# A change to a kernel

A Trainium2 kernel in raw Bass. Each change is traced through the code before it is run; then its result is given, and at the end why.

## The inputs

From the reference program:

~~~python
kernel_name = 'mk_adaln_d1_jaxref_r8_b07b06'
~~~

The reference program's inputs, by name, type and shape:

~~~text
L0_attn_x: float32 [4, 1024, 128]
L0_attn_A_log: float32 [128, 16]
L0_attn_B_param: float32 [128, 16]
L0_attn_C_param: float32 [128, 16]
L0_attn_log_dt: float32 [128]
L0_attn_in_w: float32 [256, 128]
L0_attn_in_b: float32 [256]
L0_attn_out_w: float32 [128, 128]
L0_attn_out_b: float32 [128]
L0_attn_ln_g: float32 [128]
L0_attn_ln_b: float32 [128]
L0_ffn_W_proj: float32 [128, 128]
L0_ffn_b_proj: float32 [128]
L0_ffn_W_gate: float32 [128, 8]
L0_ffn_W1: float32 [8, 128, 512]
L0_ffn_b1: float32 [8, 512]
L0_ffn_ln1_g: float32 [8, 512]
L0_ffn_ln1_b: float32 [8, 512]
L0_ffn_W2: float32 [8, 512, 128]
L0_ffn_b2: float32 [8, 128]
L0_ffn_ln_g: float32 [128]
L0_ffn_ln_b: float32 [128]
L0_c: float32 [4, 128]
L0_wmod: float32 [128, 768]
~~~

## The kernel

This version passes the check below. Parts that the changes do not touch are left out, as marked.

~~~python
import concourse.bass as bass
from concourse import mybir
from contextlib import ExitStack
FP32 = mybir.dt.float32
BF16 = mybir.dt.bfloat16
I32 = mybir.dt.int32
ALU = mybir.AluOpType
ACT = mybir.ActivationFunctionType
AX = mybir.AxisListType
P = 128
B, L, D = 4, 1024, 128
NS = 16
IC = L // P
NT = B * IC
HT = IC // 2
N = B * L
E, H = 8, 512
KC = H // P
CAPACITY = int(2.0 * N / E)
MAX_TILES = N // P + E - 1
QD = 32
JQ = P // QD
LN_EPS = 1e-5
LOG_LO = -18.420680743952367
PJ = D + E
HALVES = (slice(0, NT // 2), slice(NT // 2, NT))
OHC = 8
RANGES = ((0, 24), (24, 8))
LAG = 2
DVE_NORMS = 1
SPARE_BANK_UNITS = (5, 7)
RING = 3
AHEAD = 5
XRING = 3 * RING
TRING = 6
INSIDE = (3, 4, 5, 2, 0, 1, 6, 7)
SLOT = {k: INSIDE[k - TRING] if k >= TRING else k for k in INSIDE}
class Steps:
    def __init__(self, eng, sem):
        self.eng, self.sem, self.base, self.n = eng, sem, 0, 0
    def mark(self, ins):
        ins.then_inc(self.sem, 1)
        self.n += 1
        return self.now()
    def now(self):
        return self.base + self.n
    def settle(self, upto=None):
        self.eng.wait_ge(self.sem, self.now() if upto is None else upto)
    def enter(self, i, per):
        self.start, self.per = self.base + self.n, per
        self.base, self.n = self.start + i * per, 0
    def leave(self, rounds):
        assert self.n == self.per, (self.n, self.per)
        self.base, self.n = self.start + rounds * self.per, 0
def adaln_program(nc, x, A_log, B_param, C_param, log_dt, in_w, in_b, out_w, out_b, ln_g, ln_b,
                  W_proj, b_proj, W_gate, W1, b1, ln1_g, ln1_b, W2, b2, f_ln_g, f_ln_b, c, wmod, out):
    k_pad = nc.dram_tensor("k_pad", [D, 2 * P], FP32, kind="Internal").ap()
    la_rows = nc.dram_tensor("la_rows", [D, NS], FP32, kind="Internal").ap()
    rows = nc.dram_tensor("rows", [N, 3 * D], FP32, kind="Internal").ap()
    out_rows = out.rearrange("b l d -> (b l) d")
    ctx = ExitStack()
    with ctx:
        def sb(name, shape, dt=FP32):
            return ctx.enter_context(nc.sbuf_tensor(name, shape, dt))
        def sem(name):
            return ctx.enter_context(nc.semaphore(name))
        X = sb("X", [P, B, IC, D])
        Hh = sb("Hh", [P, B, IC, D])
        U = sb("U", [P, IC, B, D])
        Z = sb("Z", [P, IC, B, D])
        BIG = sb("BIG", [P, TRING * 4 * JQ * P])
        T = BIG[:, :].rearrange("p (s g j r) -> p s g j r", s=TRING, g=4, j=JQ)
# ... lines 73 to 75 left out
        V = sb("V", [P, QD, P])
        Wst = sb("Wst", [P, (D + 1) * NS])
        XF = U[:, :, :, :].rearrange("p a b d -> p (a b) d")
        KN = BIG[:, 0:NS * P].rearrange("p (n l) -> p n l", n=NS)
        NR = sb("NR", [P, IC, D])
        NTt = sb("NTt", [P, IC, P])
        YT2 = V[:, 0:IC, :]
        YS = sb("YS", [P, 2, 4, P])
        St = sb("St", [P, IC, QD, B])
        Stmp = sb("Stmp", [P, QD, B])
        MOD = sb("MOD", [P, 2, B, D])
        misc = sb("misc", [P, 2 * B + E])
        GT2 = YS[:, 1]
        GL = sb("GL", [P, B, D])
        GLB = sb("GLB", [P, B, D])
        GT = GL[:]
# ... lines 92 to 97 left out
        AL = sb("AL", [P, NS])
        BP = sb("BP", [P, NS])
        CP = sb("CP", [P, NS])
        LD = sb("LD", [P, 1])
        EA = sb("EA", [P, NS])
        DT = sb("DT", [P, 1])
        LA32 = sb("LA32", [P, QD])
        CB32 = sb("CB32", [P, QD])
        LAT = sb("LAT", [P, QD])
        CBT = sb("CBT", [P, QD])
        AQ = sb("AQ", [P, QD])
        KP = sb("KP", [P, 2 * P])
# ... lines 110 to 130 left out
        WPG = sb("WPG", [P, PJ])
        WPB = sb("WPB", [P, B, PJ])
        row_in = sb("row_in", [P, 2 * D])
        in_bias = sb("in_bias", [1, 2 * D])
        row_out = sb("row_out", [3, D])
        row_pj = sb("row_pj", [3, PJ])
        row_pb = sb("row_pb", [3, B * PJ])
        part_out = sb("part_out", [3, D], BF16)
        part_pb = sb("part_pb", [3, B * PJ], BF16)
        below = sb("below", [3, 2])
        gb1 = sb("gb1", [QD, 2, P])
# ... lines 142 to 148 left out
        BR = BIG[0:3, 2 * E * H:2 * E * H + (E * H + E * D) // 2].bitcast(BF16)
# ... lines 150 to 159 left out
        LG = flat_w[:, 0:NT * E].rearrange("p (t e) -> p t e", e=E)
        top = sb("top", [P, NT])
        flat_r = V[:, IC:IC + 12].rearrange("p g r -> p (g r)")
        RA = flat_r[:, 0:NT * E].rearrange("p (t e) -> p t e", e=E)
        def by_expert(slot, k):
            at = NT * E * (1 + slot) + RANGES[k][0] * E
            return flat_r[:, at:at + RANGES[k][1] * E].rearrange("p (e t) -> p e t", e=E)
        tot, inc, pos, sel = ([by_expert(slot, k) for k in range(2)] for slot in range(4))
        Mb = sb("Mb", [P, NT, E], BF16)
        erev = sb("erev", [P, E])
        k128 = sb("k128", [P, IC])
        seg = [sb(f"seg{k}", [P, E, n]) for k, (_, n) in enumerate(RANGES)]
        cmpk = flat_w[:, 1024:1024 + E * IC].rearrange("p (e i) -> p e i", e=E)
        nte = sb("nte", [P, E])
        tend = sb("tend", [P, E])
        tbeg = sb("tbeg", [P, E])
        one8 = sb("one8", [P, E])
        place, drop, tilf, begin = (V[:, IC + 15, NT * q:NT * q + NT] for q in range(4))
        placei = sb("placei", [P, NT], I32)
        rowi = sb("rowi", [P, NT], I32)
        tili = sb("tili", [P, NT], I32)
        rowb = sb("rowb", [P, NT], BF16)
        tilb = sb("tilb", [P, NT], BF16)
        iota_b = sb("iota_b", [P, P], BF16)
        giota_b = sb("giota_b", [P, MAX_TILES], BF16)
        tiota_b = sb("tiota_b", [P, NT], BF16)
        giota = sb("giota", [P, MAX_TILES])
        flat_s = SBk[:].rearrange("p g j m -> p (g j m)")
        OR = flat_s[:, 0:NT * P // 2].bitcast(BF16).rearrange("p (t r) -> p t r", t=NT)
        OT = flat_s[:, NT * P // 2:NT * P // 2 + NT * 3 * MAX_TILES // 2].bitcast(BF16).rearrange(
            "p (t c g) -> p t c g", t=NT, c=3)
        gcmp = V[:, IC + 12:IC + 15].rearrange("p g r -> p (g r)")[:, 0:E * MAX_TILES].rearrange("p (e g) -> p e g", e=E)
        texp = sb("texp", [P, MAX_TILES + 3 * RING])
# ... lines 193 to 200 left out
        NH = flat_v[:, 0:RING * H].rearrange("p (u h) -> p u h", u=RING)
        AT = flat_v[:, RING * H:2 * RING * H].rearrange("p (u k q) -> p u k q", u=RING, k=KC)
        XG = flat_s[:, 0:XRING * 3 * D].rearrange("p (u d) -> p u d", u=XRING)
        XT = flat_v[:, 2 * RING * H + RING * D:2 * RING * (H + D)].rearrange("p (u d) -> p u d", u=RING)
        FO = flat_w[:, NT * E:NT * E + RING * D].rearrange("p (u d) -> p u d", u=RING)
# ... lines 206 to 209 left out
        PS = ctx.enter_context(nc.psum_tensor("PS", [P, 8, 512], FP32))
        MODP = PS[:, 6:8, :].rearrange("p k (a m d) -> p (k a) m d", a=2, m=2)
# ... lines 212 to 263 left out
        s_rx = sem("input_rstds_ready")
        s_vh = sem("modulated_variances_ready")
        s_rh = sem("modulated_rstds_ready")
        s_nb = sem("norm_shifts_ready")
        s_var1 = sem("hidden_variance_ready")
        s_rsd1 = sem("hidden_rstd_ready")
        s_n = sem("norm_rows_ready")
        s_tp = sem("rows_transposed")
        s_nt = sem("transposes_copied")
        s_uz = sem("in_products")
        s_uze = sem("in_products_used")
        s_sin = sem("chunk_inputs")
        s_st = sem("chunk_states_ready")
        s_sbd = [sem(f"block_states_ready{c2}") for c2 in range(2)]
        s_in = sem("conv_inside_done")
        s_y = sem("conv_bank_done")
        s_ys = sem("conv_bank_copied")
        s_yt = sem("conv_bank_transposed")
        s_yz = sem("gated_bank_ready")
        s_tp2 = sem("gated_rows_transposed")
        s_nt2 = sem("gated_transposes_copied")
        s_op = sem("out_products")
        s_tp3 = sem("norm2_rows_transposed")
        s_nt3 = sem("norm2_transposes_copied")
        s_pj = sem("projections")
        s_pje = sem("projections_copied")
        s_xf = sem("token_rows_in_dram")
        s_pre = sem("shifted_rows_in_result")
        s_w12 = sem("expert_weights_loaded")
        s_m = sem("assignment_ready")
        s_cnt = sem("counts_ready")
        s_row = sem("rows_ready")
        s_ott = sem("tile_onehots_by_tile")
        s_ot = sem("tile_onehots_ready")
        s_otp = sem("tile_onehots_by_row")
        s_oh = sem("slot_onehots_ready")
        s_ids = sem("slot_tokens")
        s_idx = sem("row_numbers_ready")
        s_te = sem("tile_experts_ready")
        s_g = [sem(f"rows_gathered{u}") for u in range(XRING)]
        s_xp = sem("gathered_transposed")
        s_xt = sem("gathered_transpose_copied")
        s_h = sem("hidden_ready")
        s_nh = sem("hidden_normed")
        s_hp = sem("hidden_transposed")
        s_a = sem("gelu_ready")
        s_o = sem("expert_out")
        s_fo = sem("expert_out_scaled")
        s_f = sem("expert_rows_ready")
        s_sc = [sem(f"rows_scattered{u}") for u in range(RING)]
        s_x1 = sem("x1_ready")
        s_nl = sem("last_x1_rows_normed")
        s_x1b = sem("x1_shifted")
        s_dve = sem("dve_steps")
        s_pool = sem("pool_steps")
        def mod_row(b, m):
            return MODP[:, bass.ds(b, 1), m, :].rearrange("p a d -> p (a d)")
        def pb_product(b):
            return PS[0:3, 0, 0:PJ] if b == B - 1 else PS[0:3, 1, 64 + b * PJ:64 + b * PJ + PJ]
        def proj_banks(q):
            at = 2 if q in SPARE_BANK_UNITS else 6
            return PS[:, at:at + 2, :]
        def bc(ap, shape):
            return ap.to_broadcast(shape)
        def row_onehots(c):
            return nc.vector.tensor_tensor(OR[:, OHC * c:OHC * c + OHC], bc(iota_b[:].unsqueeze(1), [P, OHC, P]),
                                     bc(rowb[:, OHC * c:OHC * c + OHC].unsqueeze(2), [P, OHC, P]), ALU.is_equal)
        block = ctx.enter_context(nc.Block())
        @block.sync
        def _(sp):
            with nc.allow_non_contiguous_dma("small vectors"):
                for dst, src in ((AL[:], A_log), (LD[:], log_dt.rearrange("(d a) -> d a", a=1))):
                    sp.dma_start(dst, src).then_inc(s_ssm, 16)
                sp.dma_start(X[:, 0], x[0].rearrange("(i p) d -> p i d", p=P)).then_inc(s_x0, 16)
                for dst, src in ((BP[:], B_param), (CP[:], C_param)):
                    sp.dma_start(dst, src).then_inc(s_bcp, 16)
                for dst, src in ((outw, out_w), (wpr[:], W_proj), (wgt[:], W_gate),
                                 (bpc[:], b_proj.rearrange("(d a) -> d a", a=1)),
                                 (row_out[:], bass.AP(tensor=out_b.tensor, offset=0, ap=[[0, 3], [1, D]])),
                                 (row_pj[:, 0:D], bass.AP(tensor=b_proj.tensor, offset=0, ap=[[0, 3], [1, D]]))):
                    sp.dma_start(dst, src).then_inc(s_w, 16)
                for b in range(1, B):
                    sp.dma_start(X[:, b], x[b].rearrange("(i p) d -> p i d", p=P)).then_inc(s_x, 16)
# ... lines 347 to 352 left out
            sp.dma_start(k_pad, KP[:]).then_inc(s_kd, 16)
            for dst, src in ((gb1[:, 0, :], ln1_g.rearrange("e (k p) -> (e k) p", p=P)),
                             (gb1[:, 1, :], ln1_b.rearrange("e (k p) -> (e k) p", p=P)),
                             (b1n[:], b1.rearrange("e (k p) -> (e k) p", p=P)), (b2n[:], b2)):
                sp.dma_start(dst, src).then_inc(s_e, 16)
            for m, src in enumerate((f_ln_g, f_ln_b)):
                sp.dma_start(lngb[:, m, :], bass.AP(tensor=src.tensor, offset=0, ap=[[0, P], [1, D]])
                             ).then_inc(s_bc, 16)
            def toeplitz(k):
                for j in range(JQ):
                    src = bass.AP(tensor=k_pad.tensor, offset=(QD * j + 4 * k) * 2 * P,
                                  ap=[[1, P], [2 * P, 4], [1, P]])
                    sp.dma_start(T[:, SLOT[k], :, j, :], src).then_inc(s_t[k], 16)
            sp.wait_ge(s_kd, 16)
            for k in INSIDE[:TRING]:
# ... lines 368 to 382 left out
            for b in range(B):
                for h in range(2):
# ... lines 385 to 389 left out
                    sp.dma_start(out[b, i * P:(i + HT) * P].rearrange("(i p) d -> p i d", p=P),
                                 Hh[:, b, i:i + HT]).then_inc(s_pre, 16)
                sp.wait_ge(s_pje, 2 * b + 2)
                sp.dma_start(rows[b * L:(b + 1) * L, 0:D].rearrange("(i p) d -> p i d", p=P),
                             XF[:, b * IC:(b + 1) * IC, :]).then_inc(s_xf, 16)
            sp.wait_ge(s_pre, 16 * 2 * B)
            for u in range(RING):
                sp.wait_ge(s_sc[u], 16 * (MAX_TILES // RING))
        @block.gpsimd
        def _(pool):
            g = nc.gpsimd
            step = Steps(pool, s_pool)
            def count_up(dst, n, base, per, channel):
                return g.iota(dst, pattern=[[per, n]], base=base, channel_multiplier=channel,
                              allow_small_or_imprecise_dtypes=True)
# ... lines 405 to 420 left out
            g.memset(ones3[:], 1.0).then_inc(s_one, 1)
            pool.wait_ge(s_iota, 1)
            pool.wait_ge(s_one, 1)
            pool.wait_ge(s_la, 2)
            def v_exponents(c):
                n = QD // 4
                g.tensor_tensor(V[:, c * n:c * n + n, :], bc(iota_d1[:].unsqueeze(1), [P, n, P]),
                                bc(LAT[:, c * n:c * n + n].unsqueeze(2), [P, n, P]), ALU.mult).then_inc(s_vl, 1)
            def rstd(w, h, ready, done, count):
                pool.wait_ge(ready, count)
                step.mark(g.tensor_scalar(ve[:, w, h, :], mv[:, w, h, :, 1], LN_EPS, None, ALU.add))
                step.settle()
                g.tensor_tensor(rs[:, w, h, :], ve[:, w, h, :], half[:, 0:HT], ALU.pow).then_inc(done, 1)
            def zero_states(q):
                n = QD // B
                g.memset(SBk[:, n * q:n * q + n].rearrange("p g j m -> p (g j m)"), 0.0).then_inc(s_sbz, 1)
            def norm_step(q, h):
                if q > 2:
                    pool.wait_ge(s_n, q - 2)
                rstd(1, 1 - h, s_vh, s_rh, q)
                rstd(0, 1 - h, s_vx, s_rx, q + 2)
            def kernel_factors(k):
                half_n = slice(8 * k, 8 * k + 8)
                step.mark(g.tensor_tensor(KN[:, half_n], KN[:, half_n],
                                          bc(CB32[:, half_n].unsqueeze(2), [P, 8, P]), ALU.mult))
            def kernel_sum(n):
                step.settle()
                step.mark(g.tensor_tensor(KN[:, 0:n], KN[:, 0:n], KN[:, n:2 * n], ALU.add))
            rstd(0, 0, s_vx, s_rx, 1)
            pool.wait_ge(s_cb, 1)
            pool.wait_ge(s_ke, 1)
            kernel_factors(0)
            rstd(0, 1, s_vx, s_rx, 2)
# ... lines 454 to 462 left out
            for q in range(4, 2 * B - 1):
                norm_step(q, q % 2)
                v_exponents(q - 4)
            pool.wait_ge(s_n, 5)
            rstd(1, 0, s_vh, s_rh, 2 * B - 1)
            zero_states(0)
            zero_states(1)
            pool.wait_ge(s_n, 6)
            rstd(1, 1, s_vh, s_rh, 2 * B)
            v_exponents(3)
            zero_states(2)
            zero_states(3)
            count_up(iota_b[:], P, 0, 1, 0)
            count_up(giota_b[:], MAX_TILES, 0, 1, 0)
            count_up(tiota_b[:], NT, 0, 1, 0)
            count_up(erev[:], E, E, -1, 0)
            count_up(k128[:], IC, 0, P, 0)
            count_up(giota[:], MAX_TILES, 0, 1, 0)
            g.memset(one8[:], 1.0)
            for k in range(2):
                step.mark(g.memset(seg[k][:], 1.0))
            step.settle()
            for k in range(2):
                g.memset(seg[k][:, :, 0:1], 0.0)
            g.affine_select(out=lower[:], in_=onesb[:], pattern=[[1, P]], compare_op=ALU.is_gt, fill=0.0,
                            base=0, channel_multiplier=-1).then_inc(s_one, 1)
            pool.wait_ge(s_gl, 1)
            for q in range(2 * B):
                if q >= 2:
                    pool.wait_ge(s_n, 2 * B + q - 1)
                pool.wait_ge(s_vh, 2 * B + q + 1)
                g.tensor_tensor(rs[:, 1, q % 2, :], ve[:, 1, q % 2, :], half[:, 0:HT], ALU.pow).then_inc(s_rh, 1)
                u, i = q // 2, HT * (q % 2)
                pool.wait_ge(s_x1, q + 1)
                if q == 2 * B - 1:
                    pool.wait_ge(s_nl, DVE_NORMS)
                g.tensor_tensor(Hh[:, u, i:i + HT], X[:, u, i:i + HT], bc(GLB[:, u:u + 1, :], [P, HT, D]),
                                ALU.add).then_inc(s_x1b, 1)
            for n, half_t in enumerate(HALVES):
                pool.wait_ge(s_ot, n + 1)
                g.tensor_tensor(OT[:, half_t, 1, :], OT[:, half_t, 0, :],
                                bc(tiota_b[:, half_t].unsqueeze(2), [P, NT // 2, MAX_TILES]),
                                ALU.mult).then_inc(s_ott, 1)
            pool.wait_ge(s_idx, 1)
            pool.wait_ge(s_xf, 16 * 4 * B)
            last_row = pool.alloc_register("last_row")
            pool.reg_mov(last_row, N - 1)
            last_row = pool.snap(last_row, donate=True, min_val=0, max_val=N - 1)
            def gather(t):
                u = t % XRING
                if t >= XRING:
                    pool.wait_ge(s_f, t - XRING + 1)
                pool.indirect_dma_start(out=XG[:, u, :], out_offset=None, in_=rows,
                                        in_offset=bass.IndirectOffsetOnAxis(ap=idgi[:, t:t + 1], axis=0),
                                        bounds_check=last_row, oob_is_err=False).then_inc(s_g[u], 16)
            def scatter(t):
                if t == 0:
                    pool.wait_ge(s_pre, 16 * 2 * B)
                pool.wait_ge(s_f, t + 1)
                pool.indirect_dma_start(out=out_rows, out_offset=bass.IndirectOffsetOnAxis(ap=idsi[:, t:t + 1], axis=0),
                                        in_=FO[:, t % RING, :], in_offset=None,
                                        bounds_check=last_row, oob_is_err=False).then_inc(s_sc[t % RING], 16)
            for t in range(AHEAD):
                gather(t)
            for t in range(MAX_TILES + RING + 1):
                if t < MAX_TILES + RING:
                    pool.wait_ge(s_var1, t + 1)
                    g.tensor_tensor(rs1[:, t % RING, :], ve1[:, t % RING, :], half[:, 0:2],
                                    ALU.pow).then_inc(s_rsd1, 1)
# ... lines 532 to 536 left out
        def _(act):
# ... lines 538 to 542 left out
            with nc.allow_non_contiguous_dma("small vectors"):
                for dst, src in ((lngc[:], ln_g.rearrange("(d a) -> d a", a=1)),
                                 (lnbc[:], ln_b.rearrange("(d a) -> d a", a=1)),
                                 (in_bias[:], in_b.rearrange("(a e) -> a e", a=1))):
                    act.dma_start(dst, src).then_inc(s_w1, 16)
            act.wait_ge(s_ssm, 32)
            a.activation(EA[:], AL[:], ACT.Exp)
# ... lines 550 to 559 left out
            act.wait_ge(s_w1, 48)
            a.copy(inwT[:], PS[:, 0, 0:2 * D]).then_inc(s_iwc, 1)
            a.activation(inwG[:], PS[:, 0, 0:2 * D], ACT.Copy, scale=lngc[:, 0:1]).then_inc(s_inw, 1)
            act.wait_ge(s_ptr, 1)
            a.copy(outwT[:], PS[:, 5, 0:D])
            a.copy(wprT, PS[:, 5, D:2 * D]).then_inc(s_etr, 1)
            act.wait_ge(s_rp, 1)
            a.copy(row_in[0:1, :], PS[0:1, 4, 0:2 * D]).then_inc(s_rc, 1)
            act.wait_ge(s_gp, 1)
            for m in range(2):
                last = a.copy(MOD[:, m].rearrange("p b d -> p (b d)"), PS[:, 2 + m, :])
            last.then_inc(s_me, 1)
            act.wait_ge(s_r1, 1)
            a.copy(misc[:], PS[:, 5, 256:256 + 2 * B + E])
            a.copy(row_pj[:, D:PJ], PS[0:3, 5, 272:280]).then_inc(s_msc, 1)
            def tiles(buf, b, h):
                return buf[:, bass.ds(b, 1), HT * h:HT * h + HT, :].rearrange("p a i d -> p (a i) d")
            def normed(src, b, h, before, turned, clear):
                q = 2 * b + h
                act.wait_ge(s_nb, before + q + 1)
                if clear:
                    act.wait_ge(turned, q - 1)
                for i in range(HT):
                    last = a.activation(NR[:, HT * h + i, :], tiles(src, b, h)[:, i, :], ACT.Identity,
                                        bias=nb[:, h, i:i + 1], scale=rs[:, 1, h, i:i + 1])
                last.then_inc(s_n, 1)
            def turned(b, h):
                act.wait_ge(s_tp, 2 * b + h + 1)
                a.copy(NTt[:, HT * h:HT * h + HT, :], PS[:, h, :]).then_inc(s_nt, 1)
            def split_uz(b, h):
                act.wait_ge(s_uz, 2 * b + h + 1)
                src = PS[:, 2 + 2 * h:4 + 2 * h, :].rearrange("p k (a c) -> p (k a) c", a=2)
                a.copy(U[:, HT * h:HT * h + HT, bass.ds(b, 1), :].rearrange("p i a d -> p (i a) d"), src[:, :, 0:D])
                a.activation(Z[:, HT * h:HT * h + HT, bass.ds(b, 1), :].rearrange("p i a d -> p (i a) d"),
                             src[:, :, D:2 * D], ACT.Silu).then_inc(s_uze, 1)
            normed(Hh, 0, 0, 0, s_tp, False)
            act.wait_ge(s_lb, 16)
# ... lines 597 to 610 left out
            act.wait_ge(s_ptr, 2)
            a.copy(gb1T[:].rearrange("p m e k -> p (m e k)"), PS[:, 2, 0:2 * QD]).then_inc(s_etr, 1)
            act.wait_ge(s_r2, 1)
            a.copy(row_pb[:, 0:(B - 1) * PJ], PS[0:3, 1, 64:64 + (B - 1) * PJ])
            a.copy(row_pb[:, (B - 1) * PJ:], pb_product(B - 1)).then_inc(s_r2c, 1)
            act.wait_ge(s_vl, 4)
            a.activation(V[:], V[:], ACT.Exp).then_inc(s_v, 1)
            act.wait_ge(s_sbz, B)
            def block_states(c2):
                act.wait_ge(s_st, c2 + 1)
                half_g = slice(16 * c2, 16 * c2 + 16)
                for j in (2, 3):
                    a.copy(SBk[QD * j:QD * j + QD, half_g, j, :].rearrange("p g (i b) -> p i g b", b=B),
                           St[QD * j:QD * j + QD, :, half_g]).then_inc(s_sbd[c2], 1)
            block_states(0)
            for k in range(8):
                act.wait_ge(s_y, k + 1)
                if k >= 2:
                    act.wait_ge(s_yt, k - 1)
                dst = YS[:, k % 2, :, P - 1:P]
                dst = bass.AP(tensor=dst.tensor, offset=dst.offset, ap=[*dst.ap[:-1], [-1, P]])
                a.copy(dst, PS[:, k, :].rearrange("p (g q) -> p g q", g=4)).then_inc(s_ys, 1)
                if k == 1:
                    block_states(1)
            def gated(q):
                h = q % 2
                act.wait_ge(s_tp2, q + 1)
                if q >= 2:
                    act.wait_ge(s_op, q - 1)
                a.copy(YT2[:, HT * h:HT * h + HT, :], PS[:, h, :]).then_inc(s_nt2, 1)
            def projected(q):
                act.wait_ge(s_pj, q + 1)
                src = proj_banks(q).rearrange("p k (a c) -> p (k a) c", a=2)
                a.copy(XF[:, HT * q:HT * q + HT, :], src[:, :, 0:D])
                a.copy(LG[:, HT * q:HT * q + HT, :], src[:, :, D:PJ]).then_inc(s_pje, 1)
            def turned2(q):
                h = q % 2
                act.wait_ge(s_tp3, q + 1)
                a.copy(NTt[:, HT * h:HT * h + HT, :], PS[:, 4 + h, :]).then_inc(s_nt3, 1)
            gated(0)
            for q in range(2 * B + LAG + 1):
                n = q - LAG
                if q + 1 < 2 * B:
                    gated(q + 1)
                if 0 <= n < 2 * B - DVE_NORMS:
                    normed(X, n // 2, n % 2, 2 * B, s_tp3, n >= 2)
                early = 2 * B - DVE_NORMS <= n < 2 * B
                if early:
                    turned2(n)
                if n >= 1:
                    projected(n - 1)
                if 0 <= n < 2 * B and not early:
                    turned2(n)
            for n, half_t in enumerate(HALVES):
                act.wait_ge(s_ot, n + 1)
                a.activation(OT[:, half_t, 2, :], OT[:, half_t, 0, :], ACT.Identity,
                             scale=part[:, 0:1]).then_inc(s_otp, 1)
            def copy_xt(t, u, first):
                act.wait_ge(s_xp, t + 1)
                if not first:
                    act.wait_ge(s_h, t - RING + 1)
                a.copy(XT[:, u, :], PS[:, 4, 0:P]).then_inc(s_xt, 1)
            def gelu(t, u, first):
                e = act.value_load(texpi[0:1, bass.ds(t, 1)], min_val=0, max_val=E - 1)
                act.wait_ge(s_hp, t + 1)
                if not first:
                    act.wait_ge(s_o, t - RING + 1)
                for k in range(KC):
                    a.activation(AT[:, u, k, :], PS[:, 3, P * k:P * k + P], ACT.Gelu,
                                 bias=gb1T[:, 1, bass.ds(e, 1), k],
                                 scale=gb1T[:, 0, bass.ds(e, 1), k]).then_inc(s_a, 1)
# ... lines 682 to 694 left out
        def _(dve):
# ... lines 696 to 725 left out
            def tiles(buf, b, h):
                return buf[:, bass.ds(b, 1), HT * h:HT * h + HT, :].rearrange("p a i d -> p (a i) d")
            def row_stats(src, w, h):
                c = 4 * w + 2 * h
                v.memset(tick[:, c:c + 1], 0.0)
                for i in range(HT):
                    last = v.bn_stats(st[:, w, h, i, :], src[:, i, :])
                return last
            def row_means(w, h):
                c = 4 * w + 2 * h + 1
                v.memset(tick[:, c:c + 1], 0.0)
                for i in range(HT):
                    last = v.bn_aggr(mv[:, w, h, i, :], st[:, w, h, i, :])
                return last
            def shifts(h):
                return v.scalar_tensor_tensor(nb[:, h, :], mv[:, 1, h, :, 0], -1.0, rs[:, 1, h, :],
                                              ALU.mult, ALU.mult)
            def modulate(b, h, first=False, last=False):
# ... lines 744 to 747 left out
                if not last:
                    sums_x = step.mark(row_stats(tiles(X, b + h, o), 0, o))
                src, dst = tiles(X, b, h), tiles(Hh, b, h)
                ca1, sa = mod_row(b, 1), mod_row(b, 0)
                dve.wait_ge(s_vx, q + 1)
                for i in range(HT):
                    ins = v.scalar_tensor_tensor(dst[:, i, :], src[:, i, :], mv[:, 0, h, i, 0:1], ca1,
                                                 ALU.subtract, ALU.mult)
                scaled = step.mark(ins)
# ... lines 757 to 770 left out
            def three_parts(row, part_row, tmp):
                for m in range(2):
                    step.mark(v.tensor_copy(tmp, row))
                    step.settle()
                    step.mark(v.scalar_tensor_tensor(row, tmp, below[:, m:m + 1], row, ALU.mult, ALU.add))
                    step.settle()
                return v.tensor_copy(part_row, row)
# ... lines 778 to 798 left out
            step.mark(v.tensor_copy(WPG[:, 0:D], wpr[:]))
            step.mark(v.tensor_copy(WPG[:, D:PJ], misc[:, 2 * B:2 * B + E]))
            step.settle()
            for b in range(B):
# ... lines 803 to 830 left out
            for c2 in range(2):
                dve.wait_ge(s_sin, c2 + 1)
                half_g = slice(16 * c2, 16 * c2 + 16)
                sin = PS[:, 6 + c2, :].rearrange("p (g i b) -> p i g b", i=IC, b=B)
                S, decay, tmp = St[:, :, half_g], bc(AQ[:, half_g].unsqueeze(2), [P, 16, B]), Stmp[:, half_g]
                step.mark(v.tensor_copy(S[:, 1], sin[:, 0]))
                step.settle()
# ... lines 838 to 842 left out
                S = S.rearrange("p i g b -> p g i b")
                v.tensor_tensor(S, S, bc(CBT[:, half_g].unsqueeze(2).unsqueeze(3), [P, 16, IC, B]),
                                ALU.mult).then_inc(s_st, 1)
                dve.wait_ge(s_st, c2 + 1)
# ... lines 847 to 852 left out
            for k in range(8):
                if k == 3:
                    dve.wait_ge(s_r2c, 1)
                    step.mark(v.tensor_tensor(row_pb[:].rearrange("p (b e) -> p b e", b=B),
                                              row_pb[:].rearrange("p (b e) -> p b e", b=B),
                                              bc(row_pj[:].unsqueeze(1), [3, B, PJ]), ALU.add))
                    step.settle()
                    three_parts(row_pb[:], part_pb[:], part_pb[:]).then_inc(s_r2e, 1)
                dve.wait_ge(s_yt, k + 1)
                zk = Z[:].rearrange("p i b (j g) -> p g j (i b)", g=QD)[:, 4 * k:4 * k + 4]
                src = PS[:, k, :].rearrange("p (g j m) -> p g j m", g=4, j=JQ)
                for g4 in range(4):
                    last = v.tensor_tensor(zk[:, g4], src[:, g4], zk[:, g4], ALU.mult)
                last.then_inc(s_yz, 1)
            def mixer_step(q, shift_earlier=True):
# ... lines 868 to 875 left out
                step.mark(v.tensor_tensor(ps, ps, bc(MOD[:, 0, b:b + 1, :], [P, HT, D]), ALU.mult))
                if q:
                    dve.wait_ge(s_rh, 2 * B + q)
                    shifts(1 - h).then_inc(s_nb, 1)
                step.settle()
                v.tensor_tensor(xb, ps, xb, ALU.add).then_inc(s_x1, 1)
                dve.wait_ge(s_x1, q + 1)
                step.mark(row_stats(xb, 1, h))
                step.settle()
                step.mark(row_means(1, h))
                step.settle()
                v.tensor_scalar(ve[:, 1, h, :], mv[:, 1, h, :, 1], LN_EPS, None, ALU.add).then_inc(s_vh, 1)
            def normed_here(q):
                h = q % 2
                dve.wait_ge(s_rh, 2 * B + q + 1)
                dve.wait_ge(s_tp3, q - 1)
                for i in range(HT):
                    last = v.tensor_scalar(NR[:, HT * h + i, :], X[:, q // 2, HT * h + i, :],
                                           mv[:, 1, h, i, 0:1], rs[:, 1, h, i:i + 1], ALU.subtract, ALU.mult)
                last.then_inc(s_nl, 1)
            for q in range(2 * B):
                mixer_step(q)
            normed_here(2 * B - 1)
            def assign(k):
                a, n = RANGES[k]
                rng, wide = slice(a, a + n), [P, n, E]
                dve.wait_ge(s_pje, (a + n) // HT)
                step.mark(v.tensor_reduce(top[:, rng], LG[:, rng], AX.X, ALU.max))
                step.settle()
                step.mark(v.tensor_tensor(RA[:, rng], LG[:, rng], bc(top[:, rng].unsqueeze(2), wide), ALU.is_equal))
                step.settle()
                step.mark(v.tensor_tensor(RA[:, rng], RA[:, rng], bc(erev[:].unsqueeze(1), wide), ALU.mult))
                step.settle()
                step.mark(v.tensor_reduce(top[:, rng], RA[:, rng], AX.X, ALU.max))
                step.settle()
                v.tensor_tensor(Mb[:, rng], bc(erev[:].unsqueeze(1), wide), bc(top[:, rng].unsqueeze(2), wide),
                                ALU.is_equal).then_inc(s_m, 1)
            def flat(ap):
                return ap.rearrange("p e t -> p (e t)")
            def running_counts(k):
                a, n = RANGES[k]
                dve.wait_ge(s_cnt, k + 1)
                totals = PS[:, 2 * k + 1, 0:n * E].rearrange("p (t e) -> p e t", e=E)
                step.mark(v.tensor_copy(tot[k], totals))
                step.settle()
                if k:
                    step.mark(v.tensor_tensor(tot[1][:, :, 0:1], tot[1][:, :, 0:1],
                                              inc[0][:, :, RANGES[0][1] - 1:RANGES[0][1]], ALU.add))
                    step.settle()
                step.mark(v.tensor_tensor_scan(flat(inc[k]), flat(seg[k][:]), flat(tot[k]), 0.0, ALU.mult, ALU.add))
                step.settle()
            def places(k):
                a, n = RANGES[k]
                rng = slice(a, a + n)
                totals, rank = (PS[:, 2 * k + q, 0:n * E].rearrange("p (t e) -> p e t", e=E) for q in (1, 0))
                step.mark(v.tensor_tensor(pos[k], inc[k], totals, ALU.subtract))
                step.settle()
                step.mark(v.tensor_tensor(pos[k], pos[k], rank, ALU.add))
                step.settle()
                step.mark(v.tensor_tensor(sel[k], pos[k], Mb[:, rng].rearrange("p t e -> p e t"), ALU.mult))
                step.settle()
                step.mark(v.tensor_reduce(place[:, rng], sel[k].rearrange("p e t -> p t e"), AX.X, ALU.add))
                step.settle()
                step.mark(v.tensor_copy(placei[:, rng], place[:, rng]))
                step.mark(v.tensor_scalar(drop[:, rng], place[:, rng], float(CAPACITY), float(2 * NT),
                                          ALU.is_ge, ALU.mult))
                step.settle()
                step.mark(v.tensor_scalar(rowi[:, rng], placei[:, rng], P - 1, None, ALU.bitwise_and))
                step.mark(v.tensor_scalar(tili[:, rng], placei[:, rng], 7, None, ALU.arith_shift_right))
                step.settle()
                v.tensor_copy(rowb[:, rng], rowi[:, rng]).then_inc(s_row, 1)
                step.mark(v.tensor_copy(tilf[:, rng], tili[:, rng]))
            step.mark(v.memset(texp[:], 0.0))
            assign(0)
            running_counts(0)
            places(0)
            dve.wait_ge(s_row, 1)
            row_onehots(0).then_inc(s_oh, 1)
            assign(1)
            row_onehots(1).then_inc(s_oh, 1)
            running_counts(1)
            step.mark(v.tensor_scalar(nte[:], inc[1][:, :, RANGES[1][1] - 1], float(CAPACITY), None, ALU.min))
            step.settle()
            step.mark(v.tensor_tensor(cmpk, bc(nte[:].unsqueeze(2), [P, E, IC]), bc(k128[:].unsqueeze(1), [P, E, IC]),
                                      ALU.is_gt))
            step.settle()
            step.mark(v.tensor_reduce(nte[:], cmpk, AX.X, ALU.add))
            step.settle()
            step.mark(v.tensor_tensor_scan(tend[:], one8[:], nte[:], 0.0, ALU.mult, ALU.add))
            step.settle()
            step.mark(v.tensor_tensor(tbeg[:], tend[:], nte[:], ALU.subtract))
            step.settle()
            step.mark(v.tensor_tensor(RA, Mb[:], bc(tbeg[:].unsqueeze(1), [P, NT, E]), ALU.mult))
            places(1)
            step.mark(v.tensor_reduce(begin, RA, AX.X, ALU.add))
            step.settle()
            step.mark(v.tensor_tensor(tilf, tilf, drop, ALU.add))
            step.settle()
            step.mark(v.tensor_tensor(tilb[:], tilf, begin, ALU.add))
            step.settle()
            wide = [P, NT // 2, MAX_TILES]
            for half_t in HALVES:
                v.tensor_tensor(OT[:, half_t, 0, :], bc(giota_b[:].unsqueeze(1), wide),
                                bc(tilb[:, half_t].unsqueeze(2), wide), ALU.is_equal).then_inc(s_ot, 1)
            dve.wait_ge(s_row, 2)
            for c4 in range(2, NT // OHC):
                row_onehots(c4).then_inc(s_oh, 1)
            step.mark(v.tensor_tensor(gcmp, bc(giota[:].unsqueeze(1), [P, E, MAX_TILES]),
                                      bc(tend[:].unsqueeze(2), [P, E, MAX_TILES]), ALU.is_ge))
            step.settle()
            step.mark(v.tensor_reduce(texp[:, 1:1 + MAX_TILES], gcmp.rearrange("p e g -> p g e"), AX.X, ALU.add))
            step.settle()
            step.mark(v.tensor_scalar(texp[:], texp[:], float(E - 1), None, ALU.min))
            step.settle()
            rounds3 = texp[:].rearrange("p (i c) -> p i c", c=RING)
            for c3 in range(4):
                v.tensor_copy(texpr[:, :, RING * c3:RING * c3 + RING], rounds3[:, c3:c3 + MAX_TILES // RING])
            v.tensor_copy(texpi[:], texp[:, 1:1 + MAX_TILES]).then_inc(s_te, 1)
            dve.wait_ge(s_ids, 1)
            step.mark(v.tensor_copy(idf.rearrange("p c g -> p (c g)"), PS[:, 5, 0:3 * MAX_TILES]))
            step.settle()
            step.mark(v.tensor_scalar(idg, idf[:, 1, :], float(P), None, ALU.mult))
            step.mark(v.tensor_scalar(ids, idf[:, 0, :], -float(2 * N), float(2 * N), ALU.mult, ALU.add))
            step.settle()
            step.mark(v.tensor_tensor(idg, idg, idf[:, 2, :], ALU.add))
            step.settle()
            step.mark(v.tensor_tensor(ids, ids, idg, ALU.add))
            step.mark(v.tensor_copy(idgi[:], idg))
            step.settle()
            v.tensor_copy(idsi[:], ids).then_inc(s_idx, 1)
            def expert_step(t, k, rounds=None):
                static = isinstance(t, int)
                u, w = k % RING, (k - 1) % RING
# ... lines 1009 to 1048 left out
            def rounds_at(t):
                done = (t - RING - 1) // RING
                return done if done > 0 else None
# ... lines 1052 to 1061 left out
        def _(pe):
            m = nc.tensor
            def fill(bank, rows, n):
                for _ in range(n):
                    m.matmul(PS[:, bank, :], ident[:], rows, start=True, stop=True)
# ... lines 1067 to 1078 left out
            m.transpose(PS[:, 0, D:2 * D], inw[:, 1, :], ident[:]).then_inc(s_iwt, 1)
            for k, col in enumerate((2, 5)):
                for b in range(B):
                    last = m.matmul(PS[:, 2 + k, b * D:b * D + D], bc(scT[:, b:b + 1], [P, P]), wm[:, col, :],
# ... lines 1083 to 1097 left out
            def rows_turn(h, q):
                pe.wait_ge(s_n, q + 1)
                for i in range(HT):
                    last = m.transpose(PS[:, h, P * i:P * i + P], NR[:, HT * h + i, :], ident[:])
                last.then_inc(s_tp, 1)
            def in_products(h, q, clear):
                if clear:
                    pe.wait_ge(s_uze, q - 1)
                for k in range(2):
                    m.matmul(PS[:, 2 + 2 * h + k, :].rearrange("p (a c) -> p a c", a=2), pick[:],
                             bc(row_in[:].unsqueeze(1), [P, 2, 2 * D]), start=True, stop=False, skip_group_check=True)
                pe.wait_ge(s_nt, q + 1)
                for i in range(HT):
                    dst = PS[:, 2 + 2 * h + i // 2, i % 2 * 256:i % 2 * 256 + 256]
                    last = m.matmul(dst, NTt[:, HT * h + i, :], inwG[:], start=False, stop=True, skip_group_check=True)
                last.then_inc(s_uz, 1)
# ... lines 1114 to 1134 left out
            def inside(k):
                pe.wait_ge(s_t[k], 16 * JQ)
                for g in range(4 * k, 4 * k + 4):
                    for j in range(JQ):
                        last = m.matmul(PS[QD * j:QD * j + QD, k, g % 4 * P:g % 4 * P + P], Um[:, :, QD * j + g],
                                 T[:, SLOT[k], g % 4, j, :], start=(g % 4 == 0), stop=False, skip_group_check=True)
                last.then_inc(s_in, 1)
# ... lines 1142 to 1153 left out
            def between(k):
                if k % 4 == 0:
                    pe.wait_ge(s_sbd[k // 4], JQ)
                for g in range(4 * k, 4 * k + 4):
                    last = m.matmul(PS[:, k, g % 4 * P:g % 4 * P + P], SBk[:, g].rearrange("p j m -> p (j m)"),
                                    V[:, g, :], start=False, stop=True, skip_group_check=True)
                last.then_inc(s_y, 1)
            def back(k):
                pe.wait_ge(s_ys, k + 1)
                for g in range(4):
                    last = m.transpose(PS[:, k, P * g:P * g + P], YS[:, k % 2, g, :], ident[:])
                last.then_inc(s_yt, 1)
# ... lines 1166 to 1179 left out
            def gated_turn(q):
                for i in range(HT):
                    last = m.transpose(PS[:, q % 2, P * i:P * i + P], Z[:, HT * (q % 2) + i, q // 2, :], ident[:])
                last.then_inc(s_tp2, 1)
            def gated_out(q):
# ... lines 1185 to 1189 left out
                m.matmul(PS[:, 2 + h, :].rearrange("p (i d) -> p i d", i=HT), ones3[:],
                         bc(part_out[:].unsqueeze(1), [3, HT, D]), start=True, stop=False, skip_group_check=True)
                pe.wait_ge(s_nt2, q + 1)
                for i in range(HT):
# ... lines 1194 to 1196 left out
            def rows_turn2(q):
                if q < 2 * B - DVE_NORMS:
                    pe.wait_ge(s_n, 2 * B + q + 1)
                else:
                    pe.wait_ge(s_nl, q - (2 * B - DVE_NORMS) + 1)
                for i in range(HT):
                    last = m.transpose(PS[:, 4 + q % 2, P * i:P * i + P], NR[:, HT * (q % 2) + i, :], ident[:])
                last.then_inc(s_tp3, 1)
            def project(q):
                b = q // 2
                if q in SPARE_BANK_UNITS:
                    pe.wait_ge(s_x1, 2 * B)
                same = [p for p in range(q) if (p in SPARE_BANK_UNITS) == (q in SPARE_BANK_UNITS)]
                if same:
                    pe.wait_ge(s_pje, same[-1] + 1)
                for k in range(2):
                    m.matmul(proj_banks(q)[:, k, :].rearrange("p (a c) -> p a c", a=2)[:, :, 0:PJ], ones3[:],
                             bc(part_pb[:, b * PJ:b * PJ + PJ].unsqueeze(1), [3, 2, PJ]), start=True, stop=False,
                             skip_group_check=True)
                pe.wait_ge(s_nt3, q + 1)
                for i in range(HT):
                    dst = proj_banks(q)[:, i // 2, i % 2 * 256:i % 2 * 256 + PJ]
                    last = m.matmul(dst, NTt[:, HT * (q % 2) + i, :], WPB[:, b, :], start=False, stop=True,
                                    skip_group_check=True)
                last.then_inc(s_pj, 1)
            def counts(k):
                a, n = RANGES[k]
                if k == 0:
                    pe.wait_ge(s_one, 2)
                pe.wait_ge(s_m, k + 1)
                mb = Mb[:, a:a + n].rearrange("p t e -> p (t e)")
                m.matmul(PS[:, 2 * k, 0:n * E], lower[:], mb, start=True, stop=True)
                m.matmul(PS[:, 2 * k + 1, 0:n * E], onesb[:], mb, start=True, stop=True).then_inc(s_cnt, 1)
            pe.wait_ge(s_yz, 1)
            fill(0, SBk[:, 0:QD // B].rearrange("p g j m -> p (g j m)")[:, 0:512], 2)
            pe.wait_ge(s_yz, 8)
            gated_turn(0)
            pe.wait_ge(s_po, 1)
            pe.wait_ge(s_r2e, 1)
            for q in range(2 * B + LAG + 1):
                n = q - LAG
                if q + 1 < 2 * B:
                    gated_turn(q + 1)
                if q < 2 * B:
                    gated_out(q)
                early = 2 * B - DVE_NORMS <= n < 2 * B
                if early:
                    rows_turn2(n)
                if n >= 1:
                    project(n - 1)
                if 0 <= n < 2 * B and not early:
                    rows_turn2(n)
                if n == 2 * B - 1:
                    counts(0)
            spare = MOD[:, 0].rearrange("p b d -> p (b d)")
            fill(4, spare, 2)
            counts(1)
            fill(4, spare, 8)
            for t in range(NT):
                if t % (NT // 2) == 0:
                    pe.wait_ge(s_otp, t // (NT // 2) + 1)
                    pe.wait_ge(s_ott, t // (NT // 2) + 1)
                if t % OHC == 0:
                    pe.wait_ge(s_oh, t // OHC + 1)
                last = m.matmul(PS[:, 5, 0:3 * MAX_TILES], OR[:, t, :], OT[:, t].rearrange("p c g -> p (c g)"),
                                start=(t == 0), stop=(t == NT - 1))
            last.then_inc(s_ids, 1)
            fill(4, spare, 6)
            def rows_in(t, k, rounds):
                pe.wait_ge(s_g[k], 16 * rounds)
                m.transpose(PS[:, 4, 0:P], XG[:, k, 0:D], ident[:]).then_inc(s_xp, 1)
            def experts(i, name):
                regs = [pe.alloc_register(f"experts_{name}{q}") for q in range(4 * RING)]
                pe.load(regs, texpr[0:1, bass.ds(i, 1), 0:4 * RING].rearrange("p a c -> p (a c)"))
                return [pe.snap(r, donate=True, min_val=0, max_val=E - 1) for r in regs]
            def up(t, u, e):
                pe.wait_ge(s_xt, t + 1)
                m.matmul(PS[:, u, :], XT[:, u, :], W1s[:, bass.ds(e, 1), :].rearrange("p a h -> p (a h)"),
                         start=True, stop=False)
                m.matmul(PS[:, u, :], ones3[:], BR1[:, bass.ds(e, 1), :].rearrange("p a h -> p (a h)"),
                         start=False, stop=True).then_inc(s_h, 1)
            def turn(t, u):
                pe.wait_ge(s_nh, t + 1)
                for k in range(KC):
                    last = m.transpose(PS[:, 3, P * k:P * k + P], NH[:, u, P * k:P * k + P], ident[:])
                last.then_inc(s_hp, 1)
            def down(t, u, e, first):
                dst = PS[:, 5 + u, 0:D]
                if not first:
                    pe.wait_ge(s_fo, t - RING + 1)
                for k in range(KC):
                    pe.wait_ge(s_a, KC * t + k + 1)
                    m.matmul(dst, AT[:, u, k, :], W2s[:, bass.ds(e, 1), k, :].rearrange("p a d -> p (a d)"),
                             start=(k == 0), stop=False)
                m.matmul(dst, ones3[:], BR2[:, bass.ds(e, 1), :].rearrange("p a d -> p (a d)"),
                         start=False, stop=True).then_inc(s_o, 1)
            def tile_step(t, k, c, e):
                static = isinstance(t, int)
                u, after = k % RING, (k + RING) % XRING
                if not static or t + 2 < MAX_TILES:
                    up(t + 2, (u + 2) % RING, e[k + RING])
                if not static or t + RING < MAX_TILES:
                    rows_in(t + RING, after, c + 1 + (k + RING) // XRING)
                if not static or t >= 1:
                    down(t - 1, (u - 1) % RING, e[k], static and t - 1 < RING)
                turn(t, u)
# ... lines 1303 to 1323 left out
_INS = ['L0_attn_x', 'L0_attn_A_log', 'L0_attn_B_param', 'L0_attn_C_param', 'L0_attn_log_dt', 'L0_attn_in_w',
# ... lines 1325 to 1327 left out
_OUTS = [((4, 1024, 128), 'float32')]
def kernel(**inputs):
# ... lines 1330 to 1335 left out
    for name in _INS:
        a = _np.ascontiguousarray(inputs[name])
        arrays[f"in_{name}_dram"] = a
        args.append(nc.dram_tensor(f"in_{name}_dram", a.shape, _mybir.dt.from_np(a.dtype), kind="ExternalInput").ap())
    for i, (shape, dtype) in enumerate(_OUTS):
        dt = _mybir.dt.from_np(_np.dtype(dtype))
        args.append(nc.dram_tensor(f"out_{i}_dram", shape, dt, kind="ExternalOutput").ap())
# ... lines 1343 to 1347 left out
~~~

## The check

Each version is built for the chip and then run in the instruction-level simulator with its race detector on. The run must end, and the outputs must be finite and agree with the reference within bounds. A version can fail by a data race, a semaphore race, a deadlock, NaN or inf, wrong values, a read of memory that it has not written, or a refusal by the build. The simulator fills memory that was never written with NaN and refuses most reads of bytes that still belong to an earlier tile.

## Change 1, to the kernel above

~~~diff
--- before.py
+++ after.py
@@ -287,6 +287,7 @@
         s_nt3 = sem("norm2_transposes_copied")
         s_pj = sem("projections")
         s_pje = sem("projections_copied")
+        s_lg = sem("logits_copied")
         s_xf = sem("token_rows_in_dram")
         s_pre = sem("shifted_rows_in_result")
         s_w12 = sem("expert_weights_loaded")
@@ -498,11 +499,6 @@
                     pool.wait_ge(s_nl, DVE_NORMS)
                 g.tensor_tensor(Hh[:, u, i:i + HT], X[:, u, i:i + HT], bc(GLB[:, u:u + 1, :], [P, HT, D]),
                                 ALU.add).then_inc(s_x1b, 1)
-            for n, half_t in enumerate(HALVES):
-                pool.wait_ge(s_ot, n + 1)
-                g.tensor_tensor(OT[:, half_t, 1, :], OT[:, half_t, 0, :],
-                                bc(tiota_b[:, half_t].unsqueeze(2), [P, NT // 2, MAX_TILES]),
-                                ALU.mult).then_inc(s_ott, 1)
             pool.wait_ge(s_idx, 1)
             pool.wait_ge(s_xf, 16 * 4 * B)
             last_row = pool.alloc_register("last_row")
@@ -641,8 +637,8 @@
             def projected(q):
                 act.wait_ge(s_pj, q + 1)
                 src = proj_banks(q).rearrange("p k (a c) -> p (k a) c", a=2)
-                a.copy(XF[:, HT * q:HT * q + HT, :], src[:, :, 0:D])
-                a.copy(LG[:, HT * q:HT * q + HT, :], src[:, :, D:PJ]).then_inc(s_pje, 1)
+                a.copy(LG[:, HT * q:HT * q + HT, :], src[:, :, D:PJ]).then_inc(s_lg, 1)
+                a.copy(XF[:, HT * q:HT * q + HT, :], src[:, :, 0:D]).then_inc(s_pje, 1)
             def turned2(q):
                 h = q % 2
                 act.wait_ge(s_tp3, q + 1)
@@ -899,7 +895,7 @@
             def assign(k):
                 a, n = RANGES[k]
                 rng, wide = slice(a, a + n), [P, n, E]
-                dve.wait_ge(s_pje, (a + n) // HT)
+                dve.wait_ge(s_lg, (a + n) // HT)
                 step.mark(v.tensor_reduce(top[:, rng], LG[:, rng], AX.X, ALU.max))
                 step.settle()
                 step.mark(v.tensor_tensor(RA[:, rng], LG[:, rng], bc(top[:, rng].unsqueeze(2), wide), ALU.is_equal))
@@ -949,10 +945,9 @@
             assign(0)
             running_counts(0)
             places(0)
+            assign(1)
             dve.wait_ge(s_row, 1)
             row_onehots(0).then_inc(s_oh, 1)
-            assign(1)
-            row_onehots(1).then_inc(s_oh, 1)
             running_counts(1)
             step.mark(v.tensor_scalar(nte[:], inc[1][:, :, RANGES[1][1] - 1], float(CAPACITY), None, ALU.min))
             step.settle()
@@ -974,12 +969,16 @@
             step.mark(v.tensor_tensor(tilb[:], tilf, begin, ALU.add))
             step.settle()
             wide = [P, NT // 2, MAX_TILES]
-            for half_t in HALVES:
+            for n, half_t in enumerate(HALVES):
                 v.tensor_tensor(OT[:, half_t, 0, :], bc(giota_b[:].unsqueeze(1), wide),
                                 bc(tilb[:, half_t].unsqueeze(2), wide), ALU.is_equal).then_inc(s_ot, 1)
-            dve.wait_ge(s_row, 2)
-            for c4 in range(2, NT // OHC):
-                row_onehots(c4).then_inc(s_oh, 1)
+                dve.wait_ge(s_row, n + 1)
+                row_onehots(1 + 2 * n).then_inc(s_oh, 1)
+                dve.wait_ge(s_ot, n + 1)
+                v.tensor_tensor(OT[:, half_t, 1, :], OT[:, half_t, 0, :],
+                                bc(tiota_b[:, half_t].unsqueeze(2), wide), ALU.mult).then_inc(s_ott, 1)
+                if n == 0:
+                    row_onehots(2).then_inc(s_oh, 1)
             step.mark(v.tensor_tensor(gcmp, bc(giota[:].unsqueeze(1), [P, E, MAX_TILES]),
                                       bc(tend[:].unsqueeze(2), [P, E, MAX_TILES]), ALU.is_ge))
             step.settle()
@@ -1224,6 +1223,8 @@
                 if k == 0:
                     pe.wait_ge(s_one, 2)
                 pe.wait_ge(s_m, k + 1)
+                if k == 1:
+                    pe.wait_ge(s_pje, 2 * B)
                 mb = Mb[:, a:a + n].rearrange("p t e -> p (t e)")
                 m.matmul(PS[:, 2 * k, 0:n * E], lower[:], mb, start=True, stop=True)
                 m.matmul(PS[:, 2 * k + 1, 0:n * E], onesb[:], mb, start=True, stop=True).then_inc(s_cnt, 1)
~~~

### Trace

1. The hunks in order.
 - A new semaphore `s_lg`.
 - The Pool loop that wrote `OT[:, half_t, 1, :]` and raised `s_ott` goes, with its `pool.wait_ge(s_ot, n + 1)`.
 - `projected` on ACT copies `LG` first (raising `s_lg`), then `XF` (raising `s_pje`); PSUM banks 6-7, or 2-3 for units 5 and 7.
 - `assign` on DVE waits on `s_lg` in place of `s_pje`.
 - `assign(1)` moves ahead of `row_onehots(0)`; `row_onehots(1)` moves later.
 - The DVE `HALVES` loop writes OT slots 0 and 1, raises `s_ot`, `s_oh` and `s_ott`, and holds the remaining `row_onehots` calls.
 - `counts(1)` on PE waits `s_pje` at `2 * B` before writing banks 2 and 3.

2. Swapped copies: does each consumer of `s_pje` still get what it needs? `sp.wait_ge(s_pje, 2 * b + 2)` guards a DMA reading XF, and the increment now sits on the XF copy itself. `project` waits `pe.wait_ge(s_pje, same[-1] + 1)` before overwriting proj banks, which needs both reads done. The LG copy precedes the XF copy on ACT, and the Trainium skill's PSUM page gives ScalarE a strict FIFO queue, so completion of the second covers the first. The old form relied on the same relation the other way round. Eight units give eight `s_pje` and eight `s_lg`, one increment per trip.

3. `assign`: `RANGES` is ((0,24),(24,8)) and `HT` is 4, so the waits are `s_lg` 6 and 8. Unit q fills LG tiles 4q to 4q+3, so 6 covers tiles 0-23 and 8 covers 24-31. ACT may be writing LG tiles 24-31 while `assign(0)` reads 0-23; the bytes are disjoint.

4. What else did the old `s_pje` wait order for DVE? After `s_lg` 8, ACT may still be reading banks 2 and 3 for XF of unit 7. What touches those banks next? `counts(1)` writes `PS[:, 2]` and `PS[:, 3]`. Its trigger `s_m` 2 now comes only from LG, so without a guard PE could write while ACT reads. The added `if k == 1: pe.wait_ge(s_pje, 2 * B)` needs the eighth XF copy. That closes it.
 `counts(0)` writes banks 0 and 1, while the proj banks are 6-7 and 2-3. Its `s_m` 1 follows `s_lg` 6, and any XF copy still running reads other banks. Earlier users of banks 0 and 1 are `gated` copies, ahead of those projections on ACT's FIFO queue.
 DVE reads banks 0 and 1 in `places(0)` and banks 2 and 3 only after `s_cnt` 2, which follows PE's `s_pje` 8.

5. Could the reordering of `assign(1)` deadlock? It waits `s_lg` 8, needing PE `project(7)`. PE issues `counts(0)` in the trip n = 7 and `project(7)` at n = 8. `counts(0)` needs `s_m` 1 from `assign(0)`, which needs `s_lg` 6 from `project(5)` at n = 6. `project(7)` waits `s_x1` 8, `s_pje` 6 and `s_nt3` 8; the s_nt3 chain needs `s_nl`, raised by `normed_here` before `assign(0)`. None needs `s_oh`, whose first wait is in the t loop after `counts(1)`. `counts(1)` needs `s_m` 2, from `assign(1)`, and `s_pje` 8, from ACT, whose later OT loop waits on `s_ot` only after all projections. The chain has no cycle.

6. `assign(1)` between `places(0)` and `row_onehots(0)`: does it clobber anything live? It writes `top[24:32]`, `RA[24:32]` and `Mb[24:32]`. `places(0)` used ranges 0:24 plus `inc`, `pos` and `sel`, which lie past RA in `flat_r` because `by_expert` starts at `NT * E * (1 + slot)`. `rowb[0:24]` is covered by `dve.wait_ge(s_row, 1)` before `row_onehots(0)`. Later, DVE reads all of `Mb` for RA; that is after `s_cnt` 2, which PE raised after `s_m` 2. No `step.mark` was added or removed, so settle counts stay consistent.

7. The `HALVES` loop by hand. Before it, the `tilb` write is marked and settled.
 - n = 0: OT slot 0 tiles 0-15, `s_ot` 1; wait `s_row` 1; `row_onehots(1)` raises `s_oh` to 2; wait `s_ot` 1; slot 1 multiply, `s_ott` 1; `row_onehots(2)`, `s_oh` 3.
 - n = 1: slot 0 tiles 16-31, `s_ot` 2; wait `s_row` 2; `row_onehots(1 + 2)` raises `s_oh` to 4; wait `s_ot` 2; slot 1, `s_ott` 2.
 Chunks thus come in order 0, 1, 2, 3, matching PE's `s_oh, t // OHC + 1` at t = 0, 8, 16, 24. Chunks 1 and 2 read `rowb[8:24]`, inside range 0, under `s_row` 1. Chunk 3 reads `rowb[24:32]`, written in `places(1)` under `s_row` 2.
 PE at t = 0 needs `s_ott` 1 and `s_otp` 1, and at t = 16 needs 2 and 2. ACT supplies `s_otp` from `s_ot` alone. All increments of `s_ot`, `s_oh` and `s_ott` come from one engine's stream, so each wait value has one meaning.

8. The same-engine read after write on slot 0: the vector page warns that the DRAIN does not make it safe. The multiply reads `OT[:, half_t, 0, :]` after `dve.wait_ge(s_ot, n + 1)`, whose increment rides on the producer. ACT reads the same slot 0 and writes slot 2; DVE writes slot 1. With 39 bf16 per slot these are separate 78-byte runs, and two readers do not conflict.

9. Moved read: who orders `tiota_b` for DVE? Pool writes it by `count_up(tiota_b[:], NT, 0, 1, 0)`, with no increment of its own. Later Pool instructions raise `s_rh` past 2B, and `normed_here` on DVE waits `dve.wait_ge(s_rh, 2 * B + q + 1)` with q = 7, i.e. 16. That increment follows the iota on Pool. The Trainium skill gives GPSIMD a strict FIFO per core and a completion that needs all eight cores, so the iota has finished on each core's partitions by then. The write therefore precedes the read.

10. Operand legality: the new DVE multiply takes two bf16 SBUF inputs starting at partition 0 with shape [P, 16, 39], writing bf16 in SBUF. Starts are element aligned, and the broadcast form equals that of the slot 0 compare beside it. Products are integers 0 to 31, exact in bf16. The two inputs share a quadrant, so the vector hang condition is not met.

11. Removed Pool block: did its `s_ot` wait order the gathers? `XG` is `flat_s[:, 0:3456]`, overlapping OR (0-2048) and OT (2048-3920). The gathers follow `pool.wait_ge(s_idx, 1)`. `s_idx` follows DVE's `s_ids` wait, and `s_ids` follows PE's last matmul, itself after all `s_oh`, `s_otp` and `s_ott`. So every OT writer and reader, ACT included, precedes the gathers. SBk's own readers on PE finish before any `s_m`-driven work: the last printed one is the `fill(0, ...)` ahead of `gated_turn(0)`, and DVE is ordered after it through the later PE products.

12. Left out: parts of `expert_step`, `gated_out`, `modulate`, `mixer_step` and `kernel`. `s_pje` keeps its count and is raised no earlier, so a hidden waiter on it would lose nothing. One extra semaphore adds to an unseen total.

13. Weighing. No fault was found in the printed lines. The riskiest access is `counts(1)` overwriting banks 2 and 3 while ACT copies XF of unit 7 out of them; `pe.wait_ge(s_pje, 2 * B)` closes it. Next is the DVE read of `tiota_b`, closed by the `s_rh` wait in `normed_here`. The forecast is that the version runs to the end with matching results.

Verdict before the run: it passes the check (chance of passing: 91 in 100).

### Result

The version passed the check.

## Why change 1 passed

A near version failed with a data race:

~~~text
PsumBankConflict: PSUM bank conflict (core 0): PE WRITE(PS) and the earlier Activation READ(PS) both use PSUM bank 2, partitions 0-31, and nothing orders them: the earlier instruction is Activation instruction #168 and engine PE is only synchronized with Activation instructions through #167.
Prior Instruction I-880 : ACT TensorCopy out=[dt.float32@U_set+3584:[[4096, 128], [1, 512]]] in=[dt.float32@PS_set+1024:[[4096, 128], [256, 4], [1, 128]]]  update:S[projections_copied]++1
[cut]
~~~

From that version to this one:

~~~diff
--- before.py
+++ after.py
@@ -1224,4 +1224,6 @@
                     pe.wait_ge(s_one, 2)
                 pe.wait_ge(s_m, k + 1)
+                if k == 1:
+                    pe.wait_ge(s_pje, 2 * B)
                 mb = Mb[:, a:a + n].rearrange("p t e -> p (t e)")
                 m.matmul(PS[:, 2 * k, 0:n * E], lower[:], mb, start=True, stop=True)
~~~

The riskiest place is PSUM banks 2 and 3 at `counts(1)`. `projected` now copies `LG` first and raises `s_lg`, then copies `XF` and raises `s_pje`. `assign(1)` waits only on `s_lg`, so `s_m` at 2 no longer says that the last `XF` copy has ended. Unit 7 is in `SPARE_BANK_UNITS`, so that copy reads banks 2 and 3, and `counts(1)` writes `PS[:, 2 * k, ...]` and `PS[:, 2 * k + 1, ...]` with k = 1, the same banks.

The line that keeps this right is `pe.wait_ge(s_pje, 2 * B)`: 8 is reached only by the eighth `XF` copy. The near version differs by that guard alone. Its message names an ACT copy that updates `projections_copied`, writes `U_set+3584` (7 units of 512) and reads `PS_set+1024` (bank 2): the `XF` copy of unit 7. PE was ordered only through ACT #167, likely the `LG` copy. The blamed PE write is likely the `lower` matmul of `counts(1)`.

In the original kernel `assign` waited on `s_pje`, raised after both copies, so `s_m` covered both reads.

The deciding rule comes from the message and the PSUM page: two engines must not use one bank and quadrant unordered. The page reports a hardware error and damaged reads for it; this kernel on a chip is not run.

The trace in hindsight. The forecast was right. Step 4 decided it: it asked whether ACT could still read banks 2 and 3 after `s_lg` 8, and closed on the `s_pje` wait; the near run shows exactly that conflict. The recounts agree: `MAX_TILES` 39, XG 3456, OT 2048 to 3920, `s_oh` in chunk order 0, 1, 2, 3, and `s_rh` 16 for q = 7. The pass settles, for the simulator, the doubts of step 5 (deadlock), step 9 (`tiota_b`) and step 11 (gathers into XG). Step 12 rested on left-out lines, and said so.

To carry over. When a consumer's wait is moved to an earlier signal so that it starts before a producer's second PSUM read, check which later matmul relied on the old signal, through the consumer, to know that the bank was free, and that it now waits for that read itself.
